# A change to a kernel

A Trainium2 kernel in raw Bass. Each change is traced through the code before it is run; then its result is given, and at the end why.

## The inputs

From the reference program:

~~~python
kernel_name = 'mk_recurrent_d1_jaxref_r2_8f5a67'
_drawn_inputs = setup_inputs
def setup_inputs(seed: int=0):
    np.random.seed(seed)
    _w = jnp.asarray
    def _L0_attn_setup():
        import jax, jax.numpy as jnp
        import numpy as np
        from jax import lax
        B, S, H = (8, 2048, 512)
        key = jax.random.key(seed)
        ks = jax.random.split(key, 9)
        x = jax.random.normal(ks[0], (B, S, H), dtype=jnp.float32)
        time_decay = jax.random.normal(ks[1], (H,), dtype=jnp.float32) * 0.01
        time_mix_k = jnp.ones((H,), dtype=jnp.float32) * 0.5
        time_mix_v = jnp.ones((H,), dtype=jnp.float32) * 0.5
        time_mix_r = jnp.ones((H,), dtype=jnp.float32) * 0.5
        sc = 1.0 / np.sqrt(H)
        Wk = jax.random.uniform(ks[2], (H, H), jnp.float32, -sc, sc)
        Wv = jax.random.uniform(ks[3], (H, H), jnp.float32, -sc, sc)
        Wr = jax.random.uniform(ks[4], (H, H), jnp.float32, -sc, sc)
        Wo = jax.random.uniform(ks[5], (H, H), jnp.float32, -sc, sc)
        return {'x': x, 'time_decay': time_decay, 'time_mix_k': time_mix_k, 'time_mix_v': time_mix_v, 'time_mix_r': time_mix_r, 'Wk': Wk, 'Wv': Wv, 'Wr': Wr, 'Wo': Wo}
    _L0_attn_in = _L0_attn_setup()
    def _L0_ffn_setup():
        import jax, jax.numpy as jnp
        import numpy as np
        INT8_MAX = 127.0
        def _absmax_scale(x, axes):
            amax = jnp.max(jnp.abs(x), axis=axes, keepdims=True)
            return jnp.maximum(amax, 1e-12) / INT8_MAX
        key = jax.random.key(seed)
        k1, k2 = jax.random.split(key)
        lhs = jax.random.normal(k1, (4, 4096, 512), dtype=jnp.float32)
        rhs = jax.random.normal(k2, (512, 512), dtype=jnp.float32)
        return {'lhs': lhs, 'rhs': rhs}
    _L0_ffn_in = _L0_ffn_setup()
    _d = {'L0_attn_x': _L0_attn_in['x'], 'L0_attn_time_decay': _L0_attn_in['time_decay'], 'L0_attn_time_mix_k': _L0_attn_in['time_mix_k'], 'L0_attn_time_mix_v': _L0_attn_in['time_mix_v'], 'L0_attn_time_mix_r': _L0_attn_in['time_mix_r'], 'L0_attn_Wk': _L0_attn_in['Wk'], 'L0_attn_Wv': _L0_attn_in['Wv'], 'L0_attn_Wr': _L0_attn_in['Wr'], 'L0_attn_Wo': _L0_attn_in['Wo'], 'L0_ffn_rhs': _L0_ffn_in['rhs']}
    _x0 = _d['L0_attn_x']
    _d['L0_attn_x'] = jax.random.normal(jax.random.fold_in(jax.random.key(seed), 1), (8, 2048, 512), dtype=_x0.dtype)
    del _x0
    return _d
def setup_inputs(seed=0):
    import zlib
    import numpy as np
    out = dict(_drawn_inputs(seed))
    spreads = {'L0_attn_time_mix_k': (0.5, 0.2),
     'L0_attn_time_mix_v': (0.5, 0.2),
     'L0_attn_time_mix_r': (0.5, 0.2)}
    factors = {'L0_attn_time_decay': 8.0}
    for name, (base, spread) in spreads.items():
        noise = np.random.default_rng([zlib.crc32(name.encode()), seed]).standard_normal(out[name].shape)
        drawn = base * np.exp(spread * noise) if base else spread * noise
        out[name] = jnp.asarray(drawn.astype(out[name].dtype))
    for name, factor in factors.items():
        out[name] = (out[name] * factor).astype(out[name].dtype)
    return out
~~~

## The kernel

This version passes the check below.

~~~python
from contextlib import ExitStack
import concourse.bass as bass
from concourse import mybir
F32 = mybir.dt.float32
I32 = mybir.dt.int32
I16 = mybir.dt.int16
F16 = mybir.dt.float16
BF16 = mybir.dt.bfloat16
ALU = mybir.AluOpType
ACT = mybir.ActivationFunctionType
AX_X = mybir.AxisListType.X
P = 128
GT = 4
RING = 16
MAGIC = 12582912.0
LOW_BASE = 16384.0
INT8_MAX = 127.0
EXPONENT = 0x7F800000
EPS = 1e-5
def mixer_kernel(nc, x, time_decay, mix_k, mix_v, mix_r, Wk, Wv, Wr, Wo, rhs, out):
    B, S, H = x.shape
    HC = H // P
    TB = S // P
    NT = B * TB
    SEQ = TB
    GTOK = GT * P
    assert HC == GT and TB == RING and H == 512 and GTOK == 512
    GS = TB // GT
    x_rows = x.rearrange("b s h -> (b s) h")
    out_rows = out.rearrange("b s h -> (b s) h")
    with ExitStack() as ctx:
        def sb(name, shape, dt=F32):
            return ctx.enter_context(nc.sbuf_tensor(name, shape, dt))
        def psum(name):
            return ctx.enter_context(nc.psum_tensor(name, [P, 512], F32))
        def sem(name):
            return ctx.enter_context(nc.semaphore(name))
        x_sb = sb("x_sb", [P, RING, H])
        xn = sb("xn", [P, 2 * GT, H])
        y = sb("y", [P, 2, H])
        bn = sb("bn", [P, 2, 6])
        mv = sb("mv", [P, 2, GT, 2])
        vpe = sb("vpe", [P, 2, GT])
        rstd = sb("rstd", [P, 2, GT])
        mrs = sb("mrs", [P, 2, GT])
        nmr = sb("nmr", [P, 2, GT])
        amax = sb("amax", [P, 2, GT])
        lscale = sb("lscale", [P, GS, GT])
        linv = sb("linv", [P, GS, GT])
        tv = sb("tv", [P, 2, GTOK])
        tr = sb("tr", [P, 2, GTOK])
        state = sb("state", [P, 2 * HC, GTOK + 1])
        v32 = sb("v32", [P, 2, GTOK])
        r32 = sb("r32", [P, 2, GTOK])
        v_hi = sb("v_hi", [P, 2, HC, GTOK], F16)
        v_lo = sb("v_lo", [P, 2, HC, GTOK], F16)
        r_hi = sb("r_hi", [P, 2, HC, GTOK], F16)
        r_lo = sb("r_lo", [P, 2, HC, GTOK], F16)
        qT = sb("qT", [P, 2 * GT, HC * P], BF16)
        gate = sb("gate", [P, 8, H])
        f1 = gate[:, 0:2, :]
        sf = gate[:, 2:4, :]
        sr = gate[:, 4:6, :]
        p2 = gate[:, 6:8, :]
        wvo_hi = sb("wvo_hi", [P, HC, H], F16)
        wvo_lo = sb("wvo_lo", [P, HC, H], F16)
        wr_hi = sb("wr_hi", [P, HC, H], F16)
        wr_lo = sb("wr_lo", [P, HC, H], F16)
        wq = sb("wq", [P, HC, H], BF16)
        rscale = sb("rscale", [P, H])
        ident = sb("ident", [P, P])
        neg_base = sb("neg_base", [P, 1])
        ident16 = sb("ident16", [P, P], BF16)
        magic = sb("magic", [P, 1])
        neg_half = sb("neg_half", [P, GT])
        minus_one = sb("minus_one", [P, GT])
        eps = sb("eps", [P, GT])
        zero = sb("zero", [P, 1])
        td = sb("td", [P, HC])
        decay = sb("decay", [P, HC])
        mix = sb("mix", [P, 2, HC])
        omix = sb("omix", [P, 2, HC])
        mabs = sb("mabs", [P, 2, HC])
        oabs = sb("oabs", [P, 2, HC])
        csum = sb("csum", [P, 2, HC])
        cinv = sb("cinv", [P, 2, HC])
        cpow = sb("cpow", [P, 2, HC])
        amix = sb("amix", [P, 2, HC])
        bmix = sb("bmix", [P, 2, HC])
        wmax = sb("wmax", [P, 5])
        wall = sb("wall", [P, 5])
        wbound = sb("wbound", [P, 2])
        wpow = sb("wpow", [P, 2])
        wrec = sb("wrec", [P, 2])
        wscale = sb("wscale", [P, 2])
        wback = sb("wback", [P, 2])
        wrow = sb("wrow", [P, 2, HC])
        wo_in, wr_in = gate[:, 0:HC, :], gate[:, HC:2 * HC, :]
        wv_in = sb("wv_in", [P, HC, H])
        rhs_in = sb("rhs_in", [P, HC, H])
        woT = sb("woT", [P, HC, H])
        colmax = sb("colmax", [P, H])
        colscale = sb("colscale", [P, HC])
        colinv = sb("colinv", [P, HC])
        R_ps, VO_ps, F_ps, Y_ps = psum("R_ps"), psum("VO_ps"), psum("F_ps"), psum("Y_ps")
        YT_ps = Y_ps[:, :].bitcast(BF16)[:, 0:H]
        XT_ps = [psum("XT0"), psum("XT1")]
        W_ps = [psum("W0"), psum("W1")]
        wr_banks = [Y_ps, W_ps[1], R_ps, VO_ps]
        wo_banks = [F_ps, W_ps[0], Y_ps, W_ps[1]]
        wvo_banks = [W_ps[0], W_ps[1], VO_ps, F_ps]
        x_loaded = [sem(f"x_loaded{r}") for r in range(RING)]
        out_stored = [sem(f"out_stored{r}") for r in range(RING)]
        wo_loaded, wv_loaded, wr_loaded, rhs_loaded = (sem(n) for n in ("wo_loaded", "wv_loaded", "wr_loaded", "rhs_loaded"))
        mix_loaded, td_loaded = sem("mix_loaded"), sem("td_loaded")
        ident_zero, ident_ready = sem("ident_zero"), sem("ident_ready")
        wo_turned, wr_turned, wvo_done = sem("wo_turned"), sem("wr_turned"), sem("wvo_done")
        woT_ready, prep_step = sem("woT_ready"), sem("prep_step")
        decay_half, decay_ready = sem("decay_half"), sem("decay_ready")
        consts_ready, mix_ready = sem("consts_ready"), sem("mix_ready")
        colmax_ready, colmax_turned, colscale_ready = sem("colmax_ready"), sem("colmax_turned"), sem("colscale_ready")
        scales_spread, rscale_ready, rhs_scaled = sem("scales_spread"), sem("rscale_ready"), sem("rhs_scaled")
        wr_max, wvo_max, wr_max_all, wvo_max_all = (sem(n) for n in ("wr_max", "wvo_max", "wr_max_all", "wvo_max_all"))
        wr_scale_ready, wvo_scale_ready, wr_hi_ready, wvo_hi_ready = (
            sem(n) for n in ("wr_scale_ready", "wvo_scale_ready", "wr_hi_ready", "wvo_hi_ready"))
        wr_ready, wvo_ready, wq_ready = sem("wr_ready"), sem("wvo_ready"), sem("wq_ready")
        bn_part, stats_done = sem("bn_part"), sem("stats_done")
        rstd_step, rstd_done = sem("rstd_step"), sem("rstd_done")
        xn_done, amax_done, lscale_done, linv_done = sem("xn_done"), sem("amax_done"), sem("lscale_done"), sem("linv_done")
        y_done, yT_done, q_done = sem("y_done"), sem("yT_done"), sem("q_done")
        xT_done, tmix_done, carry_done, scan_done = sem("xT_done"), sem("tmix_done"), sem("carry_done"), sem("scan_done")
        v32_done, r32_done = sem("v32_done"), sem("r32_done")
        v_hi_done, r_hi_done, v_lo_done, r_lo_done = sem("v_hi_done"), sem("r_hi_done"), sem("v_lo_done"), sem("r_lo_done")
        R_done, VO_done, F_done = sem("R_done"), sem("VO_done"), sem("F_done")
        sr_done, f1_done, sf_done, p2_done = sem("sr_done"), sem("f1_done"), sem("sf_done"), sem("p2_done")
        silu_done, prod_done, out_done = sem("silu_done"), sem("prod_done"), sem("out_done")
        block = ctx.enter_context(nc.Block())
        LEAD = 13
        WVO_HALVES = ((-3, 0), (-2, 1), (-1, 2), (-1, 3))
        def each_slot(eng, slot, prepare=lambda u: None):
            for u in range(-LEAD, 1):
                prepare(u)
                slot(u, u)
            with eng.Fori(0, B - 1) as b:
                for r in range(1, SEQ + 1):
                    slot(b * SEQ + r, r)
            for u in range((B - 1) * SEQ + 1, NT):
                slot(u, u)
        def live(u, ahead):
            return not isinstance(u, int) or 0 <= u + ahead < NT
        def filling(u):
            return isinstance(u, int) and u < -1
        def groups(u, r, ahead):
            return (u + ahead) // GT if isinstance(u, int) else (u - r) // GT + (r + ahead) // GT
        def wait(eng, semaphore, value):
            if not isinstance(value, int) or value > 0:
                eng.wait_ge(semaphore, value)
        @block.sync
        def _(sp):
            def prepare(u):
                if u == -11:
                    with nc.allow_non_contiguous_dma(reason="512 values, once"):
                        sp.dma_start(mix[:, 0, :], mix_v.rearrange("(c p) -> p c", p=P)).then_inc(mix_loaded, 16)
                        sp.dma_start(mix[:, 1, :], mix_r.rearrange("(c p) -> p c", p=P)).then_inc(mix_loaded, 16)
                        sp.dma_start(td[:, :], time_decay.rearrange("(c p) -> p c", p=P)).then_inc(td_loaded, 16)
                for at, tile, weight, loaded in ((-11, wr_in, Wr, wr_loaded), (-9, wo_in, Wo, wo_loaded),
                                                 (-7, wv_in, Wv, wv_loaded), (-6, rhs_in, rhs, rhs_loaded)):
                    if u == at:
                        sp.dma_start(tile[:, :, :], weight.rearrange("(c p) n -> p c n", p=P)).then_inc(loaded, 16)
            def slot(u, r):
                if live(u, 15):
                    ring = (r + 15) % RING
                    turns = (u + 15) // RING if isinstance(u, int) else (u - r) // RING + (r + 15) // RING
                    wait(sp, out_stored[ring], turns * 16)
                    sp.dma_start(x_sb[:, ring, :], x_rows[bass.ds((u + 15) * P, P), :]).then_inc(x_loaded[ring], 16)
                if live(u, 0):
                    wait(sp, out_done, u + 1)
                    sp.dma_start(out_rows[bass.ds(u * P, P), :], x_sb[:, r % RING, :]).then_inc(out_stored[r % RING], 16)
            slot(-LEAD - 2, -LEAD - 2)
            slot(-LEAD - 1, -LEAD - 1)
            each_slot(sp, slot, prepare)
            for ring in range(RING):
                sp.wait_ge(out_stored[ring], 16 * (NT // RING))
        @block.tensor
        def _(pe):
            pe.wait_ge(ident_ready, 2)
            def turn(source, blocks, banks, turned):
                for c in blocks:
                    for o in range(HC):
                        last = pe.transpose(banks[c][:, o * P:(o + 1) * P], source[:, o, c * P:(c + 1) * P], ident[:, :])
                    last.then_inc(turned, 1)
            def turn_weights(u):
                if u == -9:
                    pe.wait_ge(wr_loaded, 16)
                    turn(wr_in, range(HC), wr_banks, wr_turned)
                if u == -6:
                    pe.wait_ge(wo_loaded, 16)
                    turn(wo_in, (0, 1), wo_banks, wo_turned)
                if u == -5:
                    pe.wait_ge(wr_ready, 2)
                    turn(wo_in, (2, 3), wo_banks, wo_turned)
                if u == -2:
                    pe.wait_ge(rscale_ready, 1)
                if -5 <= u <= -2:
                    c = u + 5
                    pe.wait_ge(wv_loaded, 16)
                    pe.wait_ge(woT_ready, HC)
                    if u == -3:
                        pe.wait_ge(wr_ready, HC)
                    for i in range(HC):
                        last = pe.matmul(wvo_banks[c][:, :], wv_in[:, i, c * P:(c + 1) * P], woT[:, i, :],
                                         start=(i == 0), stop=(i == HC - 1))
                    last.then_inc(wvo_done, 1)
                if u == -4:
                    pe.wait_ge(wr_ready, 3)
                    pe.wait_ge(colmax_ready, 1)
                    for c in range(HC):
                        last = pe.transpose(R_ps[:, c * P:(c + 1) * P], colmax[:, c * P:(c + 1) * P], ident[:, :])
                    last.then_inc(colmax_turned, 1)
                if u == -3:
                    pe.wait_ge(colscale_ready, 1)
                    for bank, values in ((F_ps, colscale), (R_ps, colinv)):
                        for c in range(HC):
                            last = pe.transpose(bank[:, c * P:(c + 1) * P], values[:, c:c + 1].to_broadcast([P, P]), ident[:, :])
                    last.then_inc(scales_spread, 1)
            def fp32_product(bank, hi, lo, w_hi, w_lo, g, j, hi_done, lo_done, group_end):
                cols = slice(j * P, (j + 1) * P)
                for c in range(HC):
                    if j == 0:
                        wait(pe, hi_done, group_end - HC + c + 1)
                        wait(pe, lo_done, group_end - HC + c + 1)
                    pe.matmul(bank[:, :], hi[:, g, c, cols], w_hi[:, c, :], start=(c == 0), stop=False)
                    pe.matmul(bank[:, :], hi[:, g, c, cols], w_lo[:, c, :], start=False, stop=False)
                    last = pe.matmul(bank[:, :], lo[:, g, c, cols], w_hi[:, c, :], start=False, stop=(c == HC - 1))
                return last
            def slot(u, r):
                if live(u, 1):
                    j = (r + 1) % GT
                    g = ((r + 1) // GT) % 2
                    group_end = u + 1 - j + GT
                    if isinstance(u, int) and u == -1:
                        pe.wait_ge(wr_ready, HC)
                        pe.wait_ge(rhs_scaled, 1)
                    wait(pe, sr_done, u + 1)
                    fp32_product(R_ps, r_hi, r_lo, wr_hi, wr_lo, g, j, r_hi_done, r_lo_done, group_end).then_inc(R_done, 1)
                    if isinstance(u, int) and u == -1:
                        pe.wait_ge(wvo_ready, HC)
                    wait(pe, p2_done, u + 1)
                    fp32_product(VO_ps, v_hi, v_lo, wvo_hi, wvo_lo, g, j, v_hi_done, v_lo_done, group_end).then_inc(VO_done, 1)
                if live(u, 6):
                    c = (r + 6) % GT
                    g = ((r + 6) // GT) % 2
                    wait(pe, xn_done, u + 6 - c + GT)
                    wait(pe, scan_done, u + 5)
                    for j in range(GT):
                        last = pe.transpose(XT_ps[r % 2][:, j * P:(j + 1) * P], xn[:, g * GT + j, c * P:(c + 1) * P], ident[:, :])
                    last.then_inc(xT_done, 1)
                if filling(u):
                    turn_weights(u)
                if live(u, 4):
                    wait(pe, y_done, u + 5)
                    wait(pe, q_done, u + 4)
                    for c in range(HC):
                        last = pe.transpose(YT_ps[:, c * P:(c + 1) * P],
                                            y[:, r % 2, :].bitcast(BF16)[:, 2 * c * P:2 * (c + 1) * P:2], ident16[:, :])
                    last.then_inc(yT_done, 1)
                if live(u, 1):
                    if isinstance(u, int) and u == -1:
                        pe.wait_ge(wq_ready, 1)
                    wait(pe, q_done, u + 2)
                    wait(pe, f1_done, u + 1)
                    for c in range(HC):
                        last = pe.matmul(F_ps[:, :], qT[:, (r + 1) % (2 * GT), c * P:(c + 1) * P], wq[:, c, :],
                                         start=(c == 0), stop=(c == HC - 1))
                    last.then_inc(F_done, 1)
            each_slot(pe, slot)
        @block.scalar
        def _(act):
            def prepare(u):
                if u == -9:
                    act.wait_ge(td_loaded, 16)
                    act.activation(td[:, :], td[:, :], ACT.Exp).then_inc(decay_half, 1)
                    act.wait_ge(decay_half, 1)
                    act.activation(decay[:, :], td[:, :], ACT.Exp, scale=-1.0).then_inc(decay_ready, 1)
                if u == -6:
                    act.wait_ge(wr_scale_ready, 1)
                    for c in range(HC):
                        act.wait_ge(wr_turned, c + 1)
                        act.activation(wr_hi[:, c, :], wr_banks[c][:, :], ACT.Copy, scale=wrow[:, 1, c:c + 1]).then_inc(wr_hi_ready, 1)
                if u == -2:
                    act.wait_ge(scales_spread, 1)
                    act.copy(rscale[:, :], F_ps[:, :]).then_inc(rscale_ready, 1)
                for at, c in WVO_HALVES:
                    if u == at:
                        act.wait_ge(wvo_scale_ready, 1)
                        act.wait_ge(wvo_done, c + 1)
                        act.activation(wvo_hi[:, c, :], wvo_banks[c][:, :], ACT.Copy, scale=wrow[:, 0, c:c + 1]).then_inc(wvo_hi_ready, 1)
            def mix_x(u, r):
                c, p = (r + 5) % GT, (r + 5) % 2
                wait(act, xT_done, u + 6)
                wait(act, r32_done, u + 4)
                act.activation(tr[:, p, :], XT_ps[p][:, :], ACT.Copy, scale=amix[:, 1, c:c + 1])
                act.activation(tv[:, p, :], XT_ps[p][:, :], ACT.Copy, scale=amix[:, 0, c:c + 1]).then_inc(tmix_done, 1)
            def upper_halves(u, r):
                c, g, p = (r + 5) % GT, ((r + 5) // GT) % 2, (r + 5) % 2
                wait(act, r32_done, u + 6)
                act.copy(r_hi[:, g, c, :], r32[:, p, :]).then_inc(r_hi_done, 1)
                wait(act, v32_done, u + 6)
                act.copy(v_hi[:, g, c, :], v32[:, p, :]).then_inc(v_hi_done, 1)
            def integers(u, r):
                wait(act, yT_done, u + 4)
                act.activation(qT[:, (r + 3) % (2 * GT), :], YT_ps.bitcast(I16), ACT.Identity,
                               bias=neg_base[:, 0:1]).then_inc(q_done, 1)
            def normalise(u, r):
                j, g, ring = (r + 9) % GT, ((r + 9) // GT) % 2, (r + 9) % RING
                wait(act, rstd_done, groups(u, r, 9) + 1)
                act.activation(xn[:, g * GT + j, :], x_sb[:, ring, :], ACT.Identity, bias=nmr[:, g, j:j + 1],
                               scale=rstd[:, g, j:j + 1]).then_inc(xn_done, 1)
            def scale_rows(u, r):
                j, g = (r + 4) % GT, ((r + 4) // GT) % GS
                wait(act, linv_done, groups(u, r, 4) + 1)
                act.activation(y[:, r % 2, :], xn[:, (g % 2) * GT + j, :], ACT.Identity, bias=magic[:, 0:1],
                               scale=linv[:, g, j:j + 1]).then_inc(y_done, 1)
            def slot(u, r):
                if filling(u):
                    if live(u, 9):
                        normalise(u, r)
                    if u == -5:
                        for c in range(HC):
                            act.wait_ge(wo_turned, c + 1)
                            act.copy(woT[:, c, :], wo_banks[c][:, :]).then_inc(woT_ready, 1)
                    if -6 <= u <= -3:
                        mix_x(u + 1, r + 1)
                    if live(u, 5):
                        upper_halves(u, r)
                    if live(u, 3):
                        integers(u, r)
                    if live(u, 4):
                        scale_rows(u, r)
                    return
                if live(u, 5):
                    mix_x(u, r)
                if live(u, 3):
                    integers(u, r)
                if live(u, 9):
                    normalise(u, r)
                if live(u, 4):
                    scale_rows(u, r)
                if live(u, 0):
                    wait(act, f1_done, u + 1)
                    wait(act, out_done, u)
                    act.activation(sf[:, r % 2, :], f1[:, r % 2, :], ACT.Sigmoid).then_inc(sf_done, 1)
                if live(u, 5):
                    upper_halves(u, r)
                if live(u, 1):
                    wait(act, R_done, u + 2)
                    act.activation(sr[:, (r + 1) % 2, :], R_ps[:, :], ACT.Sigmoid, scale=wback[:, 1:2]).then_inc(sr_done, 1)
            each_slot(act, slot, prepare)
        @block.vector
        def _(dve):
            steps = [0]
            def then(instruction):
                steps[0] += 1
                instruction.then_inc(prep_step, 1)
                dve.wait_ge(prep_step, steps[0])
            dve.memset(neg_half[:, :], -0.5)
            dve.memset(minus_one[:, :], -1.0)
            dve.memset(eps[:, :], EPS)
            dve.memset(zero[:, :], 0.0)
            dve.memset(magic[:, :], MAGIC + LOW_BASE)
            dve.memset(neg_base[:, :], -LOW_BASE).then_inc(consts_ready, 1)
            def largest(w, at):
                return dve.tensor_reduce(wmax[:, at:at + 1], w.rearrange("p c n -> p (c n)"), AX_X, ALU.max, apply_absolute_value=True)
            def weight_scale(m, done):
                one = slice(m, m + 1)
                then(dve.tensor_scalar(wpow[:, one], wbound[:, one], 1e-30, None, ALU.max))
                then(dve.tensor_scalar(wpow[:, one].bitcast(I32), wpow[:, one].bitcast(I32), EXPONENT, None, ALU.bitwise_and))
                then(dve.reciprocal(wrec[:, one], wpow[:, one]))
                dve.tensor_scalar(wback[:, one], wpow[:, one], 2.0 ** -14, None, ALU.mult)
                then(dve.tensor_scalar(wscale[:, one], wrec[:, one], 2.0 ** 14, None, ALU.mult))
                dve.tensor_scalar(wrow[:, m, :], cinv[:, m, :], wscale[:, one], None, ALU.mult).then_inc(done, 1)
            def lower_half(lo, bank, hi, scale, c, hi_ready, ready):
                dve.wait_ge(hi_ready, c + 1)
                dve.scalar_tensor_tensor(out=lo, in0=bank[:, :], scalar=scale, in1=hi,
                                         op0=ALU.mult, op1=ALU.subtract).then_inc(ready, 1)
            def prepare(u):
                if u == -9:
                    dve.wait_ge(mix_loaded, 32)
                    then(dve.tensor_scalar(omix[:, :, :], mix[:, :, :], -1.0, 1.0, ALU.mult, ALU.add))
                    dve.scalar_tensor_tensor(out=mabs[:, :, :], in0=mix[:, :, :], scalar=-1.0, in1=mix[:, :, :], op0=ALU.mult, op1=ALU.max)
                    then(dve.scalar_tensor_tensor(out=oabs[:, :, :], in0=omix[:, :, :], scalar=-1.0, in1=omix[:, :, :], op0=ALU.mult, op1=ALU.max))
                    then(dve.tensor_tensor(csum[:, :, :], mabs[:, :, :], oabs[:, :, :], ALU.add))
                    then(dve.tensor_scalar(csum[:, :, :].bitcast(I32), csum[:, :, :].bitcast(I32), EXPONENT, None, ALU.bitwise_and))
                    then(dve.tensor_scalar(cinv[:, :, :], csum[:, :, :], 2.0, None, ALU.mult))
                    then(dve.reciprocal(cpow[:, :, :], cinv[:, :, :]))
                    dve.tensor_tensor(amix[:, :, :], mix[:, :, :], cpow[:, :, :], ALU.mult)
                    dve.tensor_tensor(bmix[:, :, :], omix[:, :, :], cpow[:, :, :], ALU.mult).then_inc(mix_ready, 1)
                    dve.tensor_reduce(wmax[:, 1:2], cinv[:, 1, :], AX_X, ALU.max)
                    dve.tensor_reduce(wmax[:, 2:3], cinv[:, 0, :], AX_X, ALU.max)
                    dve.wait_ge(wr_loaded, 16)
                    largest(wr_in, 0).then_inc(wr_max, 1)
                if u == -8:
                    dve.wait_ge(wr_max_all, 1)
                    then(dve.tensor_tensor(wbound[:, 1:2], wall[:, 0:1], wall[:, 1:2], ALU.mult))
                    weight_scale(1, wr_scale_ready)
                    dve.wait_ge(wo_loaded, 16)
                    largest(wo_in, 3)
                for at, c in ((-7, 0), (-7, 1), (-4, 2), (-4, 3)):
                    if u == at:
                        lower_half(wr_lo[:, c, :], wr_banks[c], wr_hi[:, c, :], wrow[:, 1, c:c + 1], c, wr_hi_ready, wr_ready)
                if u == -5:
                    dve.wait_ge(wv_loaded, 16)
                    largest(wv_in[:, :, :], 4).then_inc(wvo_max, 1)
                if u == -4:
                    dve.wait_ge(rhs_loaded, 16)
                    dve.tensor_reduce(colmax[:, :], rhs_in[:, :, :].rearrange("p c n -> p n c"), AX_X, ALU.max,
                                      apply_absolute_value=True).then_inc(colmax_ready, 1)
                if u == -3:
                    dve.wait_ge(wvo_max_all, 1)
                    then(dve.scalar_tensor_tensor(out=wbound[:, 0:1], in0=wall[:, 3:4], scalar=float(H), in1=wall[:, 4:5],
                                                  op0=ALU.mult, op1=ALU.mult))
                    then(dve.tensor_tensor(wbound[:, 0:1], wbound[:, 0:1], wall[:, 2:3], ALU.mult))
                    weight_scale(0, wvo_scale_ready)
                    dve.wait_ge(colmax_turned, 1)
                    then(dve.tensor_reduce(colscale[:, :], R_ps[:, :].rearrange("p (c k) -> p c k", k=P), AX_X, ALU.max))
                    then(dve.tensor_scalar(colscale[:, :], colscale[:, :], 1e-12, 1.0 / INT8_MAX, ALU.max, ALU.mult))
                    dve.reciprocal(colinv[:, :], colscale[:, :]).then_inc(colscale_ready, 1)
                if u == -2:
                    dve.wait_ge(scales_spread, 1)
                    for c in range(HC):
                        last = dve.tensor_tensor(rhs_in[:, c, :], rhs_in[:, c, :], R_ps[:, :], ALU.mult)
                    last.then_inc(rhs_scaled, 1)
                for at, c in WVO_HALVES:
                    if u == at:
                        lower_half(wvo_lo[:, c, :], wvo_banks[c], wvo_hi[:, c, :], wrow[:, 0, c:c + 1], c, wvo_hi_ready, wvo_ready)
                if u == -1:
                    dve.wait_ge(rhs_scaled, 1)
                    dve.tensor_scalar(wq[:, :, :], rhs_in[:, :, :], MAGIC, MAGIC, ALU.add, ALU.subtract).then_inc(wq_ready, 1)
            def scan(u, r):
                c, g, p = (r + 5) % GT, ((r + 5) // GT) % 2, (r + 5) % 2
                st = state[:, g * HC + c, :]
                if isinstance(u, int) and u == -5:
                    dve.wait_ge(decay_ready, 1)
                wait(dve, tmix_done, u + 6)
                wait(dve, carry_done, u + 6)
                dve.tensor_tensor_scan(st[:, 1:GTOK + 1], decay[:, c:c + 1].to_broadcast([P, GTOK]), XT_ps[p][:, :],
                                       st[:, 0:1], ALU.mult, ALU.add).then_inc(scan_done, 1)
            def mixes(u, r):
                c, g, p = (r + 5) % GT, ((r + 5) // GT) % 2, (r + 5) % 2
                before = state[:, g * HC + c, 0:GTOK]
                wait(dve, scan_done, u + 6)
                wait(dve, r_lo_done, u + 5)
                wait(dve, v_hi_done, u + 5)
                if isinstance(u, int) and u < 0:
                    wait(dve, v_lo_done, u + 5)
                dve.scalar_tensor_tensor(out=r32[:, p, :], in0=before, scalar=bmix[:, 1, c:c + 1], in1=tr[:, p, :],
                                         op0=ALU.mult, op1=ALU.add).then_inc(r32_done, 1)
                dve.scalar_tensor_tensor(out=v32[:, p, :], in0=before, scalar=bmix[:, 0, c:c + 1], in1=tv[:, p, :],
                                         op0=ALU.mult, op1=ALU.add).then_inc(v32_done, 1)
            def lower_half_v(u, r):
                c, g, p = (r + 5) % GT, ((r + 5) // GT) % 2, (r + 5) % 2
                wait(dve, v_hi_done, u + 6)
                dve.tensor_tensor(v_lo[:, g, c, :], v32[:, p, :], v_hi[:, g, c, :], ALU.subtract).then_inc(v_lo_done, 1)
            def row_sums(u, r):
                ring, p = (r + 13) % RING, (r + 13) % 2
                turns = (u + 13) // RING if isinstance(u, int) else (u - r) // RING + (r + 13) // RING
                wait(dve, x_loaded[ring], turns * 16 + 16)
                dve.bn_stats(bn[:, p, :], x_sb[:, ring, :]).then_inc(bn_part, 1)
            def row_moments(u, r):
                dve.bn_aggr(mv[:, ((r + 13) // GT) % 2, (r + 13) % GT, :], bn[:, (r + 13) % 2, :]).then_inc(stats_done, 1)
            def row_maximum(u, r):
                ja, ga, gs = (r + 8) % GT, ((r + 8) // GT) % 2, ((r + 8) // GT) % GS
                wait(dve, xn_done, u + 9)
                dve.tensor_reduce(amax[:, ga, ja:ja + 1], xn[:, ga * GT + ja, :], AX_X, ALU.max,
                                  apply_absolute_value=True).then_inc(amax_done, 1)
                if ja == GT - 1:
                    wait(dve, amax_done, u + 9)
                    dve.tensor_scalar(lscale[:, gs, :], amax[:, ga, :], 1e-12, 1.0 / INT8_MAX, ALU.max, ALU.mult).then_inc(lscale_done, 1)
                    wait(dve, lscale_done, groups(u, r, 8) + 1)
                    dve.reciprocal(linv[:, gs, :], lscale[:, gs, :]).then_inc(linv_done, 1)
            def slot(u, r):
                if live(u, 0):
                    wait(dve, F_done, u + 1)
                    if isinstance(u, int) and u == 0:
                        dve.wait_ge(rscale_ready, 1)
                    dve.scalar_tensor_tensor(out=f1[:, r % 2, :], in0=F_ps[:, :], scalar=lscale[:, (r // GT) % GS, r % GT:r % GT + 1],
                                             in1=rscale[:, :], op0=ALU.mult, op1=ALU.mult).then_inc(f1_done, 1)
                if filling(u):
                    if live(u, 5):
                        scan(u, r)
                        mixes(u, r)
                    row_sums(u, r)
                    if live(u, 8):
                        row_maximum(u, r)
                    wait(dve, bn_part, u + 14)
                    row_moments(u, r)
                    return
                if live(u, 13):
                    row_sums(u, r)
                if live(u, 5):
                    scan(u, r)
                if live(u, 13):
                    wait(dve, bn_part, u + 14)
                if live(u, 5):
                    mixes(u, r)
                if live(u, 13):
                    row_moments(u, r)
                if live(u, 8):
                    row_maximum(u, r)
                if live(u, 5):
                    lower_half_v(u, r)
                if live(u, 1):
                    wait(dve, sr_done, u + 2)
                    wait(dve, VO_done, u + 2)
                    wait(dve, out_done, u)
                    dve.scalar_tensor_tensor(out=p2[:, (r + 1) % 2, :], in0=VO_ps[:, :], scalar=wback[:, 0:1],
                                             in1=sr[:, (r + 1) % 2, :], op0=ALU.mult, op1=ALU.mult).then_inc(p2_done, 1)
            each_slot(dve, slot, prepare)
        @block.gpsimd
        def _(pool):
            pool.memset(ident[:, :], 0.0).then_inc(ident_zero, 1)
            pool.wait_ge(ident_zero, 1)
            pool.affine_select(out=ident[:, :], in_=ident[:, :], compare_op=ALU.not_equal, fill=1.0, base=0,
                               pattern=[[-1, P]], channel_multiplier=1).then_inc(ident_ready, 1)
            pool.memset(ident16[:, :], 0.0).then_inc(ident_zero, 1)
            pool.wait_ge(ident_zero, 2)
            pool.affine_select(out=ident16[:, :], in_=ident16[:, :], compare_op=ALU.not_equal, fill=1.0, base=0,
                               pattern=[[-1, P]], channel_multiplier=1).then_inc(ident_ready, 1)
            pool.wait_ge(consts_ready, 1)
            def over_partitions(result, one, mine, all_done):
                pool.wait_ge(mine, 1)
                pool.partition_all_reduce(result, one, P, bass.bass_isa.ReduceOp.max).then_inc(all_done, 1)
            for c in range(HC):
                pool.memset(state[:, c, 0:1], 0.0).then_inc(carry_done, 1)
            def prepare(u):
                if u == -9:
                    over_partitions(wall[:, 0:3], wmax[:, 0:3], wr_max, wr_max_all)
                if u == -5:
                    over_partitions(wall[:, 3:5], wmax[:, 3:5], wvo_max, wvo_max_all)
            def slot(u, r):
                if live(u, 5) and not (isinstance(u, int) and u + 5 < HC):
                    c, g = (r + 5) % GT, ((r + 5) // GT) % 2
                    wait(pool, scan_done, u + 2)
                    if (r + 5) % SEQ < GT:
                        pool.tensor_tensor(state[:, g * HC + c, 0:1], zero[:, :], zero[:, :], ALU.add).then_inc(carry_done, 1)
                    else:
                        pool.tensor_tensor(state[:, g * HC + c, 0:1], state[:, (1 - g) * HC + c, GTOK:GTOK + 1], zero[:, :], ALU.add).then_inc(carry_done, 1)
                if live(u, 0):
                    wait(pool, sf_done, u + 1)
                    pool.tensor_tensor(sf[:, r % 2, :], sf[:, r % 2, :], f1[:, r % 2, :], ALU.mult).then_inc(silu_done, 1)
                    wait(pool, p2_done, u + 1)
                    wait(pool, silu_done, u + 1)
                    pool.tensor_tensor(sf[:, r % 2, :], sf[:, r % 2, :], p2[:, r % 2, :], ALU.mult).then_inc(prod_done, 1)
                    wait(pool, prod_done, u + 1)
                    pool.tensor_tensor(x_sb[:, r % RING, :], x_sb[:, r % RING, :], sf[:, r % 2, :], ALU.add).then_inc(out_done, 1)
                if live(u, 5):
                    c, g, p = (r + 5) % GT, ((r + 5) // GT) % 2, (r + 5) % 2
                    wait(pool, r_hi_done, u + 6)
                    pool.tensor_tensor(r_lo[:, g, c, :], r32[:, p, :], r_hi[:, g, c, :], ALU.subtract).then_inc(r_lo_done, 1)
                    if filling(u):
                        wait(pool, v_hi_done, u + 6)
                        pool.tensor_tensor(v_lo[:, g, c, :], v32[:, p, :], v_hi[:, g, c, :], ALU.subtract).then_inc(v_lo_done, 1)
                if live(u, 13) and (r + 13) % GT == GT - 1:
                    g = ((r + 13) // GT) % 2
                    n = groups(u, r, 13)
                    wait(pool, stats_done, u + 14)
                    pool.tensor_tensor(vpe[:, g, :], mv[:, g, :, 1], eps[:, :], ALU.add).then_inc(rstd_step, 1)
                    wait(pool, rstd_step, n * 3 + 1)
                    pool.tensor_tensor(rstd[:, g, :], vpe[:, g, :], neg_half[:, :], ALU.pow).then_inc(rstd_step, 1)
                    wait(pool, rstd_step, n * 3 + 2)
                    pool.tensor_tensor(mrs[:, g, :], mv[:, g, :, 0], rstd[:, g, :], ALU.mult).then_inc(rstd_step, 1)
                    wait(pool, rstd_step, n * 3 + 3)
                    pool.tensor_tensor(nmr[:, g, :], mrs[:, g, :], minus_one[:, :], ALU.mult).then_inc(rstd_done, 1)
            each_slot(pool, slot, prepare)
_INS = ["L0_attn_x", "L0_attn_time_decay", "L0_attn_time_mix_k", "L0_attn_time_mix_v", "L0_attn_time_mix_r",
        "L0_attn_Wk", "L0_attn_Wv", "L0_attn_Wr", "L0_attn_Wo", "L0_ffn_rhs"]
def kernel(**inputs):
    import numpy as _np
    import concourse.bacc as _bacc
    from concourse.bass_utils import run_bass_kernel_spmd as _run
    nc = _bacc.Bacc("TRN2", target_bir_lowering=False, num_devices=1)
    arrays, args = {}, []
    for name in _INS:
        a = _np.ascontiguousarray(inputs[name])
        arrays[f"in_{name}_dram"] = a
        args.append(nc.dram_tensor(f"in_{name}_dram", a.shape, mybir.dt.from_np(a.dtype), kind="ExternalInput").ap())
    out = nc.dram_tensor("out_dram", inputs["L0_attn_x"].shape, F32, kind="ExternalOutput").ap()
    mixer_kernel(nc, *args, out)
    r = _run(nc, [arrays], core_ids=[0])
    return r.results[0]["out_dram"]
~~~

## The check

Each version is built for the chip and then run in the instruction-level simulator with its race detector on. The run must end, and the outputs must be finite and agree with the reference within bounds. A version can fail by a data race, a semaphore race, a deadlock, NaN or inf, wrong values, a read of memory that it has not written, or a refusal by the build. The simulator fills memory that was never written with NaN and refuses most reads of bytes that still belong to an earlier tile.

## Change 1, to the kernel above

~~~diff
--- before.py
+++ after.py
@@ -76,6 +76,7 @@
         minus_one = sb("minus_one", [P, GT])
         eps = sb("eps", [P, GT])
         zero = sb("zero", [P, 1])
+        early_sigmoid = sb("early_sigmoid", [P, 1])
         td = sb("td", [P, HC])
         decay = sb("decay", [P, HC])
         mix = sb("mix", [P, 2, HC])
@@ -282,7 +283,9 @@
                     act.activation(td[:, :], td[:, :], ACT.Exp).then_inc(decay_half, 1)
                     act.wait_ge(decay_half, 1)
                     act.activation(decay[:, :], td[:, :], ACT.Exp, scale=-1.0).then_inc(decay_ready, 1)
-                if u == -6:
+                    act.wait_ge(consts_ready, 1)
+                    act.activation(early_sigmoid[:, :], zero[:, :], ACT.Sigmoid)
+                if u == -5:
                     act.wait_ge(wr_scale_ready, 1)
                     for c in range(HC):
                         act.wait_ge(wr_turned, c + 1)
@@ -329,6 +332,8 @@
                         for c in range(HC):
                             act.wait_ge(wo_turned, c + 1)
                             act.copy(woT[:, c, :], wo_banks[c][:, :]).then_inc(woT_ready, 1)
+                    if u == -6:
+                        act.wait_ge(mix_ready, 1)
                     if -6 <= u <= -3:
                         mix_x(u + 1, r + 1)
                     if live(u, 5):
@@ -405,7 +410,7 @@
                     weight_scale(1, wr_scale_ready)
                     dve.wait_ge(wo_loaded, 16)
                     largest(wo_in, 3)
-                for at, c in ((-7, 0), (-7, 1), (-4, 2), (-4, 3)):
+                for at, c in ((-5, 0), (-5, 1), (-4, 2), (-4, 3)):
                     if u == at:
                         lower_half(wr_lo[:, c, :], wr_banks[c], wr_hi[:, c, :], wrow[:, 1, c:c + 1], c, wr_hi_ready, wr_ready)
                 if u == -5:
~~~

### Trace

1. The diff, hunk by hunk.
- `early_sigmoid`, [P, 1] F32, is a new SBUF tensor.
- In the scalar `prepare(-9)`, a wait on `consts_ready` is added, then a Sigmoid from `zero` into `early_sigmoid`. The four `wr_hi` copies (Y_ps, W1, R_ps, VO_ps) move from `u == -6` to `u == -5`.
- The scalar `slot(-6)` waits `mix_ready` before `mix_x(-5)`.
- On the vector engine, the `wr_lo` halves for c = 0 and 1 move from `prepare(-7)` to `prepare(-5)`.

2. Space and operands. The tensor adds 4 bytes per partition. The large buffers come to about 190 KiB against about 208 KiB usable, so there is room. Both operands of the Sigmoid are F32 in SBUF, which the scalar engine reads and writes.

3. Who writes `zero` before the Sigmoid reads it? `dve.memset(zero[:, :], 0.0)` precedes `dve.memset(neg_base[:, :], -LOW_BASE).then_inc(consts_ready, 1)` on one in-order engine, and `act.wait_ge(consts_ready, 1)` follows. The count is 1 and is never changed again; gpsimd waits for the same value. No other instruction writes `zero`, and none touches `early_sigmoid`. The access closes.

4. Does `mix_x(-5)` lose its order after `amix`? Formerly the scalar wait on `wr_scale_ready` at -6 came later than `amix` in the vector stream. Now `mix_x(-5)` in `slot(-6)` runs before that wait. The diff adds `act.wait_ge(mix_ready, 1)`. The increment sits on the `bmix` instruction, directly after the `amix` one. The Trainium skill states that the VectorE queue is strict FIFO, and that an increment on an engine instruction fires on its completion; `bmix` completing therefore follows `amix`. Later `mix_x` calls sit behind this wait on the same engine. Closed by the added line.

5. Do other scalar reads rely on the wait that moved? `normalise` waits `rstd_done` itself. `scale_rows` first runs at u = -4 and reads `magic`, covered by `consts_ready`. `integers` reads `neg_base` later still. `wrow` is read only in the moved block, after its own `wr_scale_ready` wait, and in the wvo block, after `wvo_scale_ready`. None is exposed.

6. Can the moved blocks deadlock around u = -5?
- Scalar `slot(-6)`: `normalise` makes `xn_done` 4 (samples 0 to 3 at -9 to -6). Tensor `slot(-6)` needs `xn_done` -6+6-0+4 = 4, then gives `xT_done` 1, which `mix_x(-5)` awaits. Its `r32_done` target is -1 and is skipped. Tensor has not yet waited on `wr_ready`.
- Vector `slot(-6)`: `row_maximum` needs `xn_done` 3, available from scalar `slot(-7)`. It finishes and gives `stats_done` 8.
- Scalar `prepare(-5)`: `wr_scale_ready` came from vector `prepare(-8)`, `wr_turned` from tensor -9. It gives `wr_hi_ready` 1 to 4.
- Vector `prepare(-5)`: the halves need `wr_hi_ready` 1 and 2, then give `wr_ready` 2. Then `wv_loaded`, and `wvo_max` for gpsimd.
- Tensor `slot(-5)`: `xT_done` 2 comes first, then the wait for `wr_ready` 2, then `wo_turned` 3 and 4.
- Scalar `slot(-5)`: `normalise` needs `rstd_done` 2, from gpsimd `slot(-6)` on `stats_done` 8. The `woT` copies need `wo_turned` 1 to 4, all provided. `upper_halves` needs `r32_done` 1, from vector `slot(-5)`, whose scan needs `tmix_done` 1, already made.
- Tensor then gets `woT_ready` 4 for the first weight product.
- At -4, vector takes `wr_hi_ready` 3 and 4 first, giving `wr_ready` 4, and `colmax_ready` after.
There is no cycle.

7. Do the banks now live too long? Y_ps and W1 hold turned Wr until the halves are done. Their next tensor write is `turn(wo_in, (2, 3), ...)`, after `pe.wait_ge(wr_ready, 2)`. R_ps is next written at -4 after `wr_ready` 3, and VO_ps at -3 after `wr_ready` 4. The turns at -6 use F_ps and W0, which Wr does not use. XT banks are apart.

8. Could the scalar and vector engines read one bank together, now that both work at -5? The Trainium skill says that two readers of one bank and quadrant collide. `lower_half` opens with `dve.wait_ge(hi_ready, c + 1)`, so vector reads bank c only after scalar has finished it, while scalar moves to bank c+1. No overlap.

9. What did the removed vector wait at -7 also order? Between -7 and -5 vector runs only `row_sums`, `row_maximum` and `row_moments`, with waits on `x_loaded`, `xn_done` and `bn_part`. `decay` is guarded by `decay_ready`. The first reader of `wr_lo`, at u = -1, still waits `wr_ready` 4. Nothing is lost.

10. Weighing. The riskiest new access is the read of `amix` in `mix_x(-5)` ahead of the old ordering wait; `act.wait_ge(mix_ready, 1)` closes it. Arithmetic is unchanged, bank reuse stays behind `wr_ready`, and the waits form no cycle. The forecast is a pass.

Verdict before the run: it passes the check (chance of passing: 94 in 100).

### Result

The version passed the check.

## Why change 1 passed

A near version failed with a data race:

~~~text
RaceCondition: Single-core race (core 0)
READ(amix) without proper synchronization with prior op WRITE(amix) which is DVE instruction #22, but this READ is only synchronized with DVE instructions through #14.
Prior Instruction I-2863 : DVE TensorTensor wait:S[prep_step]>=6 out=[dt.float32@amix_set:[[8, 128], [1, 8]]] in=[dt.float32@mix_set:[[8, 128], [1, 8]], dt.float32@cpow_set:[[8, 128], [1, 8]]] op=AluOpType.mult 
Current Instruction I-2131 : ACT Activation wait:S[xT_done]>=1 out=[dt.float32@tr_set:[[1024, 128], [1, 512]]] in=[dt.float32@XT0_set:[[512, 128], [1, 512]], 0, dt.float32@amix_set+4:[[8, 128], [1, 1]], 0] func=ActivationFunctionType.Copy 
~~~

From that version to this one:

~~~diff
--- before.py
+++ after.py
@@ -333,4 +333,6 @@
                             act.wait_ge(wo_turned, c + 1)
                             act.copy(woT[:, c, :], wo_banks[c][:, :]).then_inc(woT_ready, 1)
+                    if u == -6:
+                        act.wait_ge(mix_ready, 1)
                     if -6 <= u <= -3:
                         mix_x(u + 1, r + 1)
~~~

The change could most easily have broken at the first `mix_x`, whose `tr` activation reads `amix[:, 1, 0:1]`. In the kernel before change 1, the scalar queue met `act.wait_ge(wr_scale_ready, 1)` in `prepare(-6)`, ahead of that read. The vector engine issues that increment after `amix`. Moving the block to `prepare(-5)` puts the wait after the read.

The near version lacks `act.wait_ge(mix_ready, 1)`. Its message names the pair: READ of `amix_set+4` at `xT_done>=1` against the WRITE, DVE #22. Synchronisation reaches only #14, which fits a count from 1: six memsets, then four `bn_stats`/`bn_aggr` pairs in slots -13 to -10. That is what `stats_done` 4 orders through `rstd_done` 1, `xn_done` 4 and `xT_done` 1. In `prepare(-9)`, `amix` is the eighth instruction, hence #22.

The added wait targets the increment on `bmix`, issued directly after `amix`. The deciding rule is a skill page's: engines run independently unless a semaphore orders them, and an increment on an engine instruction fires at completion. The skill's PSUM page gives VectorE a strict FIFO queue, so `bmix` done covers `amix`. Bank reuse stays behind `wr_ready` 2, 3 and 4. The pass settles nothing about the chip.

The trace in hindsight. Step 4 decided it: it saw that the old `wr_scale_ready` wait now comes after the `amix` read, and closed the gap with `mix_ready`. The near version's race is on that very pair. Recounted, the values in step 6 hold: `xn_done` 4 for the first transpose, `stats_done` 8 before `rstd_done` 2, and `wr_ready` 2 before the last two Wo turns. The pass settles, for the simulator, the doubts over deadlock in step 6 and bank reuse in step 7. Step 8 rests on its `hi_ready` waits. No step rested on left-out lines.

To carry over. When a block that holds a semaphore wait moves later on its engine's queue, list the reads between its old and new place that relied on that wait for another engine's write, and check that each still comes behind a wait that covers that write.
